# A change to a kernel

A Trainium2 kernel in raw Bass. Each change is traced through the code before it is run; then its result is given, and at the end why.

## The inputs

The reference program's inputs, by name, type and shape:

~~~text
x: float32 [4, 512, 128]
ctx_1024: float32 [4, 154, 128]
mask_Bx1xSxS2_if1: int32 [4, 1, 512, 154]
L0_xattn_w_sim: float32 [384]
L0_xattn_b_sim: float32 [1]
L0_xattn_W_qv: float32 [512, 128]
L0_xattn_b_qv: float32 [128]
L0_ffn_Wg: float32 [128, 8]
L0_ffn_bg: float32 [8]
L0_ffn_W0: float32 [8, 128, 512]
L0_ffn_b0: float32 [8, 512]
L0_ffn_W1: float32 [8, 128, 512]
L0_ffn_b1: float32 [8, 512]
L0_ffn_W2: float32 [8, 512, 128]
L0_ffn_b2: float32 [8, 128]
L1_xattn_Wv: float32 [8, 8]
L1_xattn_Wk: float32 [8, 8]
L1_xattn_Wq: float32 [8, 8]
L1_xattn_Wo: float32 [128, 128]
L1_xattn_bo: float32 [128]
L1_ffn_wg: float32 [128, 8]
L1_ffn_W1: float32 [8, 128, 512]
L1_ffn_b1: float32 [8, 512]
L1_ffn_W2: float32 [8, 512, 128]
L1_ffn_b2: float32 [8, 128]
L2_xattn_ln_gamma: float32 [128]
L2_xattn_ln_beta: float32 [128]
L2_xattn_w_q: float32 [128, 1024]
L2_xattn_w_kv: float32 [128, 2048]
L2_xattn_w_out: float32 [1024, 128]
L2_xattn_b_out: float32 [128]
L2_xattn_gate: float32 [1]
L2_ffn_wg: float32 [128, 8]
L2_ffn_w1: float32 [8, 128, 256]
L2_ffn_w2: float32 [8, 256, 128]
L3_xattn_w_q: float32 [128, 1024]
L3_xattn_w_k: float32 [128, 1024]
L3_xattn_w_v: float32 [128, 1024]
L3_xattn_w_o: float32 [1024, 128]
L3_ffn_W_router: float32 [128, 8]
L3_ffn_b_router: float32 [8]
L3_ffn_W1: float32 [8, 128, 512]
L3_ffn_b1: float32 [8, 512]
L3_ffn_W2: float32 [8, 512, 128]
L3_ffn_b2: float32 [8, 128]
~~~

## The kernel

This version passes the check below. Parts that the changes do not touch are left out, as marked.

~~~python
import math
import concourse.bass as bass
from concourse import mybir
from contextlib import ExitStack
def xattn_moe_stack(nc, t, out):
    F32, F32R, BF16 = mybir.dt.float32, mybir.dt.float32r, mybir.dt.bfloat16
    U32, I32 = mybir.dt.uint32, mybir.dt.int32
    ALU, ACT, AX = mybir.AluOpType, mybir.ActivationFunctionType, mybir.AxisListType
    B, S, D = t["x"].shape
    SK = t["ctx_1024"].shape[1]
    P = 128
    TB = S // P
# ... lines 13 to 21 left out
    NEX = 4
# ... lines 23 to 51 left out
    SMALL = [None, [("g", 0), ("rank", 0), ("g", 1), ("rank", 1), ("g", 2), ("rank", 2), ("g", 3), ("rank", 3)]]
# ... lines 53 to 56 left out
    NST = B * 4
    PREPS = 13
    SPOT = (0, 2, 3, 4, 5, 6, 7, 8, 9, 10, 11, 12, 13)
# ... lines 60 to 67 stand in the diff
        names = [("prep", g, i) for g in range(2) for i in range(PREPS)] + [("x", 0)]
        for st in range(NST):
            def spot(k):
                return [("prep", st // B + 1, SPOT.index(4 * (st % B) + k))] if B <= st < NST - B and 4 * (st % B) + k in SPOT else []
            def behind(at):
                return BEHIND.get((st, at), [])
            late, later = 0 < st, 2 <= st
            names += [("pt", st - 1, 1)] * late + spot(0) + spot(1) + behind("A") + [("pt", st - 1, 2)] * late
            names += [("pt", st - 1, 3)] * late + [("y", st - 2)] * later + [("pt", st - 1, 4)] * late + spot(2) + behind("C")
            names += spot(3) + behind("D") + [("pt", st, 0)]
        names += ENDING
        place = {name: r for r, name in enumerate(names)}
        by_act = [name[0] in ("t", "x") or name[0] == "pt" and name[2] in (0, 2, 4) for name in names]
        copied = [name[0] == "prep" and name[2] in (0, 1) + tuple(range(4, 12)) for name in names]
        return place, by_act, copied
# ... lines 83 to 95 stand in the diff
    RING = [None, ring1(), ring(2), ring(3)]
    PLACE, BY_ACT, COPIED = RING[2]
# ... lines 98 to 104 left out
    BANK = [None] + [banks(sorted(RING[l][0], key=RING[l][0].get)) for l in (1, 2, 3)]
# ... lines 106 to 110 left out
    with ExitStack() as ctx:
        def sb(name, shape, dt=F32):
            return ctx.enter_context(nc.sbuf_tensor(name, shape, dt))
# ... lines 114 to 117 left out
        def over(name, shape, dt, offset):
            return nc.alloc_sbuf_tensor_at(name, shape, dt, offset=offset), offset + -(-4 * math.prod(shape[1:]) // 32) * 32
# ... lines 120 to 132 left out
        ident = sb("ident", [P, P])
# ... lines 134 to 140 left out
        ctxT = sb("ctxT", [P, B * SK + 8])
# ... lines 142 to 144 left out
        row_any = sb("row_any", [P, NT])
        row_neg = sb("row_neg", [P, NT])
# ... lines 147 to 153 stand in the diff
        gate = sb("gate", [P, 1])
        tgate = sb("tgate", [P, 1])
# ... lines 156 to 168 left out
        wP = [sb(f"wP{n}", [P, 4 * P]) for n in range(3)]
# ... lines 170 to 190 left out
        pt_at = here()
        pt_room = sb("pt_room", [P, 8, S])
        pt_s = [over(f"pt_s{c}", [P, S], F32, pt_at + 2048 * c)[0] for c in range(4)]
        oT_s = [[over(f"oT_s{j}{n}", [P, S], F32R, pt_at + 2048 * (4 + 2 * j + n))[0] for n in range(2)] for j in range(2)]
        kp, at_ = [], arena_at
        for u in range(2):
            kp.append([])
            for n in range(2):
                w, at_ = over(f"kp{u}{n}", [P, 4, B * SK], F32R, at_)
                kp[u].append(w)
        vv_at, vr_at = [], []
        m_hl, wqT, wkT, wo_hl, vv, vr, pp = [], [], [], [[], []], [], [], []
        for n in range(2):
            w, at_ = over(f"m_hl{n}", [P, 4, P], F32R, at_)
            m_hl.append(w)
            w, at_ = over(f"wqT{n}", [P, 2, P], F32R, at_)
            wqT.append(w)
            w, at_ = over(f"wkT{n}", [P, 4, P], F32R, at_)
            wkT.append(w)
        for u in range(2):
            for n in range(2):
                w, at_ = over(f"wo_hl{u}{n}", [P, 2, P], F32R, at_)
                wo_hl[u].append(w)
            vv_at.append(at_)
            w, at_ = over(f"vv{u}", [P, B, 4 * 64], F32, at_)
            vv.append(w)
            vr_at.append(at_)
            w, at_ = over(f"vr{u}", [P, B, 64], F32, at_)
            vr.append(w)
            w, at_ = over(f"pp{u}", [P, TB, 5, P], F32, at_)
            pp.append(w)
        w, at_ = over("pt_s4", [P, S], F32, at_)
        pt_s.append(w)
        kz1 = [at(f"kz1{u}", [P, 4, B * SK], F32R, 16384 * u) for u in range(2)]
# ... lines 225 to 233 stand in the diff
        ex, at_ = over("ex", [P, NEX, 2, SK], F32, at_)
        nmx8 = sb("nmx8", [P, 8, 2])
        sm8 = sb("sm8", [P, 8, 2])
        rc1 = sb("rc1", [P, TB, 4])
# ... lines 238 to 267 left out
        xg = over("xg", [P, 3 * E, XC], F32, pt_at)[0]
        xs = [over(f"xs{u}", [P, CAPACITY], F32, mask_at + 1312 * u)[0] for u in range(2)]
        y_s = [over(f"y_s{u}", [P, 3, D], F32, pt_at + 12480 + 1536 * u)[0] for u in range(2)]
# ... lines 271 to 286 left out
        at_ = pt_at + 2944
        def early(name, shape, dt=F32):
            nonlocal at_
            tensor, at_ = over(name, shape, dt, at_)
# ... lines 291 to 321 left out
        at_ = mask_at
        def table(name, shape, dt=F32):
            nonlocal at_
            tensor, at_ = over(name, shape, dt, at_)
# ... lines 326 to 343 left out
        at_ = arena_at + 93504
        def small(name, shape, dt=F32):
            nonlocal at_
            tensor, at_ = over(name, shape, dt, at_)
# ... lines 348 to 355 left out
        late = small("late", [P, NRUN])
# ... lines 357 to 371 left out
        ps = ctx.enter_context(nc.psum_tensor("ps", [P, 8, 512], F32))
# ... lines 373 to 412 left out
        n_full = sem("n_full"); n_hi = sem("n_hi"); n_fa = sem("n_fa"); n_fd = sem("n_fd")
# ... lines 414 to 443 left out
        def full(l, name):
            return n_full, before_ring(l, lambda r: len(r[0])) + RING[l][0][name] + 1
# ... lines 446 to 448 left out
        def drained(l, r):
            by = RING[l][1][r]
            return n_fa if by else n_fd, before_ring(l, lambda x: x[1].count(by)) + RING[l][1][:r + 1].count(by)
        def bank_of(l, name):
            return BANK[l][0][RING[l][0][name]]
# ... lines 454 to 504 left out
        def _(sp):
# ... lines 506 to 531 left out
            for n, name in enumerate(("L1_xattn_Wq", "L1_xattn_Wk", "L1_xattn_Wv")):
                for h in range(HEADS):
                    sp.dma_start(wP[n][dh * h:dh * h + dh, rows * h:rows * h + dh], t[name].rearrange("o d -> d o"), allow_slow_non_contiguous=True).then_inc(in_l1, 16)
            sp.dma_start(woP[:, 0, :], t["L1_xattn_Wo"]).then_inc(in_l1, 16)
            def raw_weights(l, groups):
# ... lines 537 to 543 left out
                for g in groups:
                    if l == 2 and g == 0:
                        sp.wait_ge(*full(1, ("q", NST - 1)))
                    if l == 3 and g < 2:
                        sp.wait_ge(*full(2, ("prep", g + 2, PREPS - 1)))
                        sp.wait_ge(n_wo, g + 3)
                    if g >= 2:
                        sp.wait_ge(*full(l, ("prep", g - 2, PREPS - 1)))
# ... lines 552 to 619 left out
            def routed():
                def weights(e):
                    u = e % 6
# ... lines 623 to 629 stand in the diff
                    sp.dma_start(w2_e[u][:, :, :], t["L1_ffn_W2"][e].rearrange("(c p) d -> p c d", p=P)).then_inc(k_w[u], 16)
                sp.wait_ge(k_blank, 1)
# ... lines 632 to 671 left out
        def _(pool):
# ... lines 673 to 677 left out
            pool.memset(ident[:, :], 0.0).then_inc(const_g, 1)
# ... lines 679 to 732 left out
            def attention0():
# ... lines 734 to 738 left out
                def normalise(b, h):
                    pool.wait_ge(z_rc, b + 1)
                    rows = weight[b % 2][:, 2 * h:2 * h + 2, :]
                    pool.tensor_tensor(rows, rows, rc0[:, TB * b + 2 * h:TB * b + 2 * h + 2].rearrange("p (n a) -> p n a", a=1).broadcast_to([P, 2, SK]), ALU.mult).then_inc(z_nr, 1)
# ... lines 743 to 814 left out
            def before_heads(l):
                if l == 2:
                    pool.wait_ge(k_yp, E)
                if l == 1:
# ... lines 819 to 826 stand in the diff
                            ins = pool.memset(pp[u][:, :, 4, :], 0.0)
                if l < 3:
# ... lines 829 to 847 left out
            def normalise_heads(l):
                def low_x(b):
                    pool.wait_ge(*drained(l, RING[l][0]["x", b]))
# ... lines 851 to 855 left out
                def normalise(st, m):
                    tt = 8 * st + m
                    pool.wait_ge(n_r, base(l - 1, 8 * NST) + tt + 1)
                    w, j = ex[:, tt % NEX, :, :], m // 4
                    r = rc8[:, tt % 8, :].rearrange("p (h a) -> p h a", a=1)
                    pool.tensor_tensor(pp[st % 2][:, m % 4, 2 * j:2 * j + 2, :], w[:, :, 0:P], r.broadcast_to([P, 2, P]), ALU.mult)
                    pool.tensor_tensor(pp[st % 2][:, m % 4, 4, :].rearrange("p (h c) -> p h c", h=4)[:, 2 * j:2 * j + 2, 0:SK - P],
                                       w[:, :, P:SK], r.broadcast_to([P, 2, SK - P]), ALU.mult).then_inc(n_z, 1)
                if l == 1:
# ... lines 865 to 876 left out
                    for st in range(NST):
                        if st >= 2:
                            pool.wait_ge(*full(l, ("pt", st - 2, 4)))
# ... lines 880 to 886 left out
                for st in range(NST):
# ... lines 888 to 903 left out
                    if st % B == 1 and st < NST - B:
                        if st >= 2:
                            pool.wait_ge(*full(l, ("y", st - 2)))
# ... lines 907 to 922 left out
        def _(act):
            def copy_(out_, in_, sem_, **kw):
                return act.activation(out_, in_, ACT.Identity, **kw).then_inc(sem_, 1)
            for m in range(2):
                act.wait_ge(ctxT_ps, m + 1)
                copy_(ctxT[:, m * 2 * SK:(m + 1) * 2 * SK], ps[:, m, 0:2 * SK], c_hi_ok)
                act.activation(c_hl[0][:, m * 2 * SK:(m + 1) * 2 * SK], ps[:, m, 0:2 * SK], ACT.Identity).then_inc(c_hi_ok, 1)
# ... lines 930 to 933 left out
            def xT_of(s, b):
# ... lines 935 to 937 left out
                act.activation(xnT[:, bsl(b)], bank, ACT.Identity, **how).then_inc(xT_ok, 1)
# ... lines 939 to 1021 left out
            def heads(l):
# ... lines 1023 to 1037 left out
                def copy_pt(st, c):
                    if 0 <= st < NST:
                        name = ("pt", st, c)
                        act.wait_ge(*full(l, name))
                        if c < 4:
                            wait(act, n_va, sides(l) + 2 * st - 1 + c // 2)
                        else:
                            wait(act, n_pv, sides(l) + 2 * st)
                        act.activation(pt_s[c][:, :], ps[:, bank_of(l, name), :], ACT.Identity).then_inc(n_fa, 1)
                def high_out(st, j):
                    if 0 <= st < NST:
                        if st == 0:
                            act.wait_ge(n_xl, base(l - 1, B) + 1)
                        act.wait_ge(n_pv, sides(l) + 2 * st + j + 1)
                        if st:
                            act.wait_ge(*full(l, ("y", st - 1)))
                        act.activation(oT_s[j][0][:, :], ps[:, 5 + j, :], ACT.Identity).then_inc(n_oh, 1)
                def turned_x(b):
                    act.wait_ge(*full(l, ("x", b)))
# ... lines 1057 to 1059 left out
                    act.activation(x_hi[:, bsl(b)], bank, ACT.Identity, **how).then_inc(n_fa, 1)
# ... lines 1061 to 1115 left out
            def heads1():
                l, s = 1, 2
                def prep1(g, i):
                    name = ("prep", g, i)
                    if i < 2:
                        act.wait_ge(*full(l, name))
                        act.activation(kz_hi1[i][:, :], ps[:, bank_of(l, name), 0:2 * SK], ACT.Identity).then_inc(n_hi, 1)
                def queries(st):
                    if st < NST:
                        name = ("q", st)
                        act.wait_ge(*full(l, name))
                        act.activation(q_hi1[st % 2][:, :], ps[:, bank_of(l, name), :], ACT.Identity).then_inc(n_hi, 1)
                def exps(st, m):
                    if st < NST:
                        tt = 8 * st + m
                        if m == 0 and st >= 2:
                            act.wait_ge(*full(l, ("pt", st - 2, 4)))
# ... lines 1133 to 1136 left out
                def copy_pt(st, c):
                    if 0 <= st < NST:
                        name = ("pt", st, c)
# ... lines 1140 to 1150 stand in the diff
                        ins = act.activation(y_second[:, n * D:(n + 1) * D], y_second[:, n * D:(n + 1) * D], ACT.Identity, scale=r_w[:, 1, n:n + 1])
                    ins.then_inc(s_a, 1)
                act.preload_act_table(ACT.Exp)
                act.wait_ge(*full(l, ("w", 0)))
                act.activation(wo1[:, :], ps[:, bank_of(l, ("w", 0)), 0:P], ACT.Identity).then_inc(n_fa, 1)
# ... lines 1156 to 1161 left out
                queries(0)
# ... lines 1163 to 1168 left out
                queries(1)
# ... lines 1170 to 1172 left out
                exps(0, 7)
                copy_pt(0, 0)
# ... lines 1175 to 1189 stand in the diff
                    exps(st, 6)
                    exps(st, 7)
                    copy_pt(st, 0)
# ... lines 1193 to 1195 left out
                def columns(e):
# ... lines 1197 to 1201 left out
                    act.activation(xs[e % 2][:, :], ps[:, e % 2, 0:CAPACITY], ACT.Identity).then_inc(k_x, 1)
                def gelus(e):
                    if e >= 2:
                        act.wait_ge(k_yp, e - 1)
                    for c in range(4):
                        a = 4 * e + c
# ... lines 1208 to 1217 stand in the diff
                likelihoods(1)
                tail_xT(l, 2)
# ... lines 1220 to 1238 left out
            def sorted_runs():
# ... lines 1240 to 1249 left out
                def columns(k):
                    act.wait_ge(s_xp, k + 1)
                    wait(act, s_h, 2 * (k - 1))
                    act.activation(xc_r[k % 2][:, 0:P * TALL[k]], ps[:, 4, 0:P * TALL[k]], ACT.Identity).then_inc(s_x, 1)
# ... lines 1254 to 1260 left out
                def turned(b):
                    act.wait_ge(*by_p("cps", b))
                    act.activation(cT[:, b, :], ps[0:TB * E, 6, b * P:(b + 1) * P], ACT.Identity).then_inc(s_a, 1)
# ... lines 1264 to 1270 left out
                def batch_exps(b):
                    act.wait_ge(z_bb, b + 1)
                    act.activation(nbmax[:, b:b + 1], ps[:, 1, 0:1], ACT.Identity).then_inc(z_nb, 1)
                    act.wait_ge(z_nb, b + 1)
                    act.activation(eb[:, tiles(b)], mx0b[:, tiles(b)], ACT.Exp, bias=nbmax[:, b:b + 1]).then_inc(z_eb, 1)
                def turned_weights(b, h):
                    act.wait_ge(z_t, 2 * b + h + 1)
                    wait(act, z_hq, 2 * (b - 1) + h + 1)
                    act.activation(weightT[h][:, :], ps[0:CK, 4, :], ACT.Identity).then_inc(z_pt, 1)
                def attended(b):
                    act.wait_ge(z_hq, 2 * b + 2)
                    wait(act, z_y, b - 1)
                    act.activation(hqT[b % 2][:, :], ps[:, 6, :], ACT.Identity).then_inc(z_hqc, 1)
# ... lines 1284 to 1321 left out
                act.activation(bias_r[:, :, :], ps[:, 7, 0:8 * NRUN].rearrange("p (c k) -> p c k", c=8), ACT.Identity).then_inc(s_a, 1)
# ... lines 1323 to 1344 left out
        def _(dve):
# ... lines 1346 to 1350 left out
            dve.wait_ge(const_g, 3)
            dve.tensor_copy(ones_r[:, :], ones[0:1, 0:CK])
# ... lines 1353 to 1359 stand in the diff
            link(dve.tensor_scalar(w2rep[:, :], ones[:, :], w_sim[:, 1:2], None, ALU.mult))
            for w in (gamma, beta):
# ... lines 1362 to 1414 left out
            def tail_sum(l, b):
                dve.wait_ge(*full(l, ("f", b)))
                if l == 1:
                    dve.wait_ge(p_add, B + 2 * (B - 1) + b + 1)
                dve.tensor_tensor(x_tok[:, tiles(b), :], x_tok[:, tiles(b), :],
                                  ps[:, bank_of(l, ("f", b)), :].rearrange("p (n d) -> p n d", n=TB), ALU.add).then_inc(n_fd, 1)
            def tail_statistics(l, b):
                dve.wait_ge(*drained(l, RING[l][0]["f", b]))
                statistics((2 * l + 1), b, x_tok)
            def tail_scale(l, b):
                scale((2 * l + 1), b, x_tok)
# ... lines 1426 to 1444 left out
            def low_context():
                dve.tensor_tensor(c_hl[1][:, :], ctxT[:, 0:B * SK], c_hl[0][:, :].bitcast(F32), ALU.subtract).then_inc(c_ok, 1)
            def prep(l, g, i):
# ... lines 1448 to 1452 left out
                else:
                    dve.wait_ge(*full(l, name))
# ... lines 1455 to 1470 left out
                ins.then_inc(n_fd, 1)
# ... lines 1472 to 1522 left out
                link(dve.tensor_tensor(t_["full"][:, :, :, :], counts.rearrange("p (a e k) -> p a e k", a=1, k=1).broadcast_to([P, 2, E, 8]),
                                       step_r[:, :, :].rearrange("p a (e k) -> p a e k", e=1).broadcast_to([P, 2, E, 8]), ALU.is_gt))
                link(dve.tensor_reduce(sizes[:, :, :], t_["full"][:, :, :, :], AX.X, ALU.add))
                link(dve.tensor_tensor(sizes[:, 1, :], sizes[:, 1, :], sizes[:, 0, :], ALU.subtract))
                link(dve.tensor_tensor(t_["before"][:, :, :], t_["tri"][:, :, :], sizes[:, :, :].rearrange("p (c a) e -> p c (a e)", c=1).broadcast_to([P, ITEMS + 1, ITEMS]), ALU.mult))
                link(dve.tensor_reduce(begin[:, :], t_["before"][:, :, :], AX.X, ALU.add))
# ... lines 1529 to 1643 left out
            def heads1():
# ... lines 1645 to 1657 left out
                def prep1(g, i):
                    name = ("prep", g, i)
                    u, bank = g % 2, bank_of(l, name)
                    if i < 2:
# ... lines 1662 to 1664 left out
                        for h in range(4):
                            r = slice(32 * h, 32 * h + 32)
                            ins = dve.scalar_tensor_tensor(out=kz1[u][r, h, i * 2 * SK:(i + 1) * 2 * SK], in0=kz_hi1[i][r, :].bitcast(F32),
# ... lines 1668 to 1678 stand in the diff
                        name = ("q", st)
                        dve.wait_ge(*high_done(l, name))
                        dve.scalar_tensor_tensor(out=q_pk1[st % 2][:, :], in0=q_hi1[st % 2][:, :].bitcast(F32), scalar=neg_lo[:, 0:1],
                                                 in1=ps[:, bank_of(l, name), :], op0=ALU.mult, op1=ALU.add).then_inc(n_fd, 1)
                def maxima(st, m):
                    tt = 8 * st + m
                    if st < NST:
                        dve.wait_ge(n_s, tt + 1)
                        dve.tensor_reduce(nmx8[:, tt % 8, :], ps[:, tt % 3, 0:2 * SK].rearrange("p (h s) -> p h s", h=2),
                                          AX.X, ALU.max, negate=True).then_inc(n_m, 1)
                def copy_pt(st, c):
                    if 0 <= st < NST:
                        name = ("pt", st, c)
                        dve.wait_ge(*full(l, name))
                        wait(dve, n_va, st)
                        dve.tensor_copy(pt_s[c][:, :], ps[:, bank_of(l, name), :]).then_inc(n_fd, 1)
# ... lines 1695 to 1705 stand in the diff
                prep1(0, 3)
                for i in range(4):
# ... lines 1708 to 1713 left out
                queries(0)
                maxima(0, 0)
                maxima(0, 1)
                scale(2, 2, x_tok, True)
                normal_first(3)
                maxima(0, 2)
                maxima(0, 3)
                maxima(0, 4)
                queries(1)
                maxima(0, 5)
                scale(2, 3, x_tok, True)
                maxima(0, 6)
                maxima(0, 7)
                for st in range(1, NST):
# ... lines 1728 to 1757 stand in the diff
                tail_scale(l, 2)
                tail_sum(l, 3)
                nearest(1)
                slots(1)
                tail_statistics(l, 3)
                nearest(2)
                tail_scale(l, 3)
# ... lines 1765 to 1781 left out
            def heads(l):
# ... lines 1783 to 1788 left out
                def maxima(st, m):
                    tt = 8 * st + m
                    if st < NST:
                        dve.wait_ge(n_s, base(l, 8 * NST) + tt + 1)
                        dve.tensor_reduce(nmx8[:, tt % 8, :], ps[:, tt % 3, 0:2 * SK].rearrange("p (h s) -> p h s", h=2),
                                          AX.X, ALU.max, negate=True).then_inc(n_m, 1)
                    if 0 < tt <= 8 * NST:
                        dve.wait_ge(n_e, base(l, 8 * NST) + tt)
                        wait(dve, n_z, base(l - 1, 8 * NST) + tt - 8)
                        dve.reciprocal(rc8[:, (tt - 1) % 8, :], sm8[:, (tt - 1) % 8, :]).then_inc(n_r, 1)
                def copy_pt(st, c):
                    if 0 <= st < NST:
                        name = ("pt", st, c)
                        dve.wait_ge(*full(l, name))
                        wait(dve, n_va, sides(l) + 2 * st - 1 + c // 2)
                        dve.tensor_copy(pt_s[c][:, :], ps[:, bank_of(l, name), :]).then_inc(n_fd, 1)
# ... lines 1805 to 1808 left out
                def add_up(st):
                    if 0 <= st < NST:
                        g, b = ORDER[st]
                        cols = bsl(b)
                        dve.wait_ge(*full(l, ("y", st)))
                        if st >= B:
                            dve.wait_ge(*drained(l, RING[l][0]["y", max(x for x in range(st) if ORDER[x][1] == b)]))
# ... lines 1816 to 1820 left out
                        ins.then_inc(n_fd, 1)
                        if l == 2 and st == LAST[b]:
                            dve.wait_ge(gate_ok, 1)
                            dve.wait_ge(*drained(l, RING[l][0]["y", st]))
# ... lines 1825 to 2147 left out
        def _(pe):
# ... lines 2149 to 2175 left out
            def tail_sum(l, b, *ready):
                wait(pe, *held_by(l, ("f", b)))
                pe.wait_ge(*ready)
                for k in range(TB):
                    last = pe.transpose(ps[:, bank_of(l, ("f", b)), k * P:(k + 1) * P], acc[:, b * S + k * P:b * S + (k + 1) * P], ident[:, :])
                last.then_inc(n_full, 1)
# ... lines 2182 to 2200 left out
            def rank(l, b):
                wait(pe, *held_by(l, ("rk", b)))
                pe.wait_ge(q_oh, B * (l - 2) + b + 1)
                at_ = ps[:, bank_of(l, ("rk", b)), 0:TB * E].rearrange("p (n e) -> p n e", e=E)
                mm(at_, tri[:, :], both[:, tiles(b), :], start=True, stop=False)
                for k in range(TB - 1):
                    mm(at_[:, k + 1:TB, :], ones[:, :], both[:, b * TB + k:b * TB + k + 1, :].broadcast_to([P, TB - 1 - k, E]), start=False, stop=False)
                mm(at_, ones[:, :], total[:, b:b + 1, :].broadcast_to([P, TB, E]), start=False, stop=True).then_inc(n_full, 1)
# ... lines 2209 to 2312 left out
            def heads(l):
                def slot(name):
                    return slot_of(l, name)
# ... lines 2316 to 2332 left out
                def transposes(st, c):
# ... lines 2334 to 2339 left out
                    last.then_inc(n_full, 1)
                def values(st, j):
# ... lines 2342 to 2344 left out
                    pe.wait_ge(*drained(l, RING[l][0]["pt", st, 2 * j]))
                    pe.wait_ge(*drained(l, RING[l][0]["pt", st, 2 * j + 1]))
                    pe.wait_ge(*drained(l, RING[l][0]["prep", g, 3]))
# ... lines 2348 to 2352 left out
                def rest_values(st):
# ... lines 2354 to 2356 left out
                    pe.wait_ge(*drained(l, RING[l][0]["pt", st, 4]))
                    pe.wait_ge(*drained(l, RING[l][0]["prep", g, 12]))
                    for i in range(2):
                        for j in range(2):
                            h = 2 * j + i
                            r = slice(32 * h, 32 * h + 32)
                            last = mm(ps[64 * i:64 * i + 64, 5 + j, :], vr[g % 2][r, b, :], pt_s[4][r, :], start=False, stop=True,
                                      tile_position=(32 * h, 64 * i))
                            if i:
                                last.then_inc(n_pv, 1)
                def project(st):
                    if not 0 <= st < NST:
                        return
                    g = ORDER[st][0]
                    bank = slot(("y", st))
                    pe.wait_ge(n_ol, outs(l) + 2 * st + 2)
                    pe.wait_ge(n_wo, base(l - 1, 4) + g + 1)
                    for j in range(2):
                        last = product(ps[:, bank, :], [w[:, j, :] for w in wo_hl[g % 2]], [w[:, :] for w in oT_s[j]], first=(j == 0), last=(j == 1))
                    last.then_inc(n_full, 1)
                def turned_x(b):
# ... lines 2378 to 2381 left out
                    last.then_inc(n_full, 1)
# ... lines 2383 to 2421 left out
                rank(l, 0)
# ... lines 2423 to 2426 left out
                project(st - 1)
                transposes(st, 2)
                tail_sum(l, 2, *summed(l, 2))
                values(st, 1)
                rest_values(st)
                rank(l, 1)
                project(st)
                tail_sum(l, 3, *summed(l, 3))
                tail_xT(l, 2)
                logits(l, 2)
                rank(l, 2)
# ... lines 2438 to 2440 left out
                rank(l, 3)
                if l == 2:
                    for i in range(PREPS):
                        prep(3, 0, i)
                    for bank in RB:
                        pe.wait_ge(*drained(3, max(RING[3][0]["prep", 0, i] for i in range(PREPS) if bank_of(3, ("prep", 0, i)) == bank)))
                region(l)
            def heads1():
                l, s = 1, 2
                def slot(name):
                    wait(pe, *held_by(l, name))
                    return bank_of(l, name)
                def prep1(g, i):
# ... lines 2454 to 2467 stand in the diff
                        bank = slot(("q", st))
                        g, b = st // B, st % B
                        if g == 0:
                            pe.wait_ge(xT_ok, B * s + b + 1)
                        mm(ps[:, bank, :], wP[0][:, g * P:(g + 1) * P], xnT[:, bsl(b)], start=True, stop=True).then_inc(n_full, 1)
                def scores(st, m):
# ... lines 2474 to 2477 left out
                    if m == 0:
                        pe.wait_ge(*drained(l, RING[l][0]["q", st]))
                        pe.wait_ge(*drained(l, RING[l][0]["prep", g, 1]))
                    wait(pe, n_e, tt - 2)
                    keys = slice(b * SK, (b + 1) * SK)
# ... lines 2483 to 2485 left out
                def transposes(st, c):
# ... lines 2487 to 2492 left out
                    bank = slot(("pt", st, c))
                    for k in range(TB):
                        keys = pe1[st % 2][:, k, c, 0:P] if c < 4 else pr1[st % 2][:, k, :, :].rearrange("p h c -> p (h c)")
                        last = pe.transpose(ps[:, bank, k * P:(k + 1) * P], keys, ident[:, :])
                    last.then_inc(n_full, 1)
                def values(st):
# ... lines 2499 to 2501 left out
                    for c in range(4):
                        pe.wait_ge(*drained(l, RING[l][0]["pt", st, c]))
                    pe.wait_ge(*drained(l, RING[l][0]["prep", g, 2]))
                    wait(pe, n_on, st - 1)
# ... lines 2506 to 2514 stand in the diff
                        return
# ... lines 2516 to 2535 stand in the diff
                pe.wait_ge(l1_rep, 1)
                pe.wait_ge(mb_ok, B)
# ... lines 2538 to 2545 left out
                queries(0)
# ... lines 2547 to 2552 left out
                queries(1)
# ... lines 2554 to 2559 left out
                for st in range(1, NST):
                    scores(st, 0)
                    rest_values(st - 2)
                    transposes(st - 1, 1)
                    scores(st, 1)
# ... lines 2565 to 2578 stand in the diff
                    transposes(st - 1, 4)
                    scores(st, 6)
                    transposes(st, 0)
                    scores(st, 7)
                st = NST - 1
                def logits1(b):
                    pe.wait_ge(*small_free(l, ("g", b)))
                    pe.wait_ge(*drained(l, RING[l][0]["t", b]))
                    for k in range(b * TB, (b + 1) * TB):
                        last = mm(ps[:, 0, k * E:(k + 1) * E], xnT[:, k * P:(k + 1) * P], wg[:, l, :], start=True, stop=True)
                    last.then_inc(k_lg, 1)
                def rank(b):
                    pe.wait_ge(k_oh, 2 * b + 2)
                    pe.wait_ge(*small_free(l, ("rank", b)))
                    at_ = ps[:, 0, P + b * TB * E:P + (b + 1) * TB * E].rearrange("p (n e) -> p n e", e=E)
                    mm(at_, tri[:, :], oh[:, 0, tiles(b), :], start=True, stop=False)
                    for k in range(TB - 1):
                        mm(at_[:, k + 1:TB, :], ones[:, :], oh[:, 0, b * TB + k:b * TB + k + 1, :].broadcast_to([P, TB - 1 - k, E]), start=False, stop=False)
                    mm(at_, ones[:, :], cum[:, b:b + 1, :].broadcast_to([P, TB, E]), start=False, stop=True).then_inc(k_rank, 1)
                def columns(e):
# ... lines 2599 to 2601 left out
                    for k in range(3):
                        r = min(P, CAPACITY - k * P)
                        last = pe.transpose(ps[:, e % 2, k * P:k * P + r], xg[0:r, 3 * e + k, 0:D], ident[0:r, 0:r])
# ... lines 2605 to 2614 left out
                def down1(e):
# ... lines 2616 to 2621 left out
                        for c in range(4):
                            last = mm(ps[0:r, 5 + u, k * P:(k + 1) * P], h_s[u][:, c, k * P:k * P + r], w2_e[e % 6][:, c, :], start=(c == 0), stop=(c == 3))
# ... lines 2624 to 2644 stand in the diff
                tail_xT(l, 3)
                rank(2)
                prep(2, 0, 0)
                logits1(3)
                prep(2, 0, 1)
                prep(2, 0, 2)
                rank(3)
# ... lines 2652 to 2662 left out
                for bank in RB:
                    names = [name for name in RING[2][0] if name[0] == "prep" and name[1] == 0 and bank_of(2, name) == bank]
                    pe.wait_ge(*drained(2, RING[2][0][names[-1]]))
# ... lines 2666 to 2674 left out
            def sorted_runs():
                def similarities(b):
                    keys = slice(b * SK, (b + 1) * SK)
# ... lines 2678 to 2734 left out
                def rank(b):
                    pe.wait_ge(*by_v("oh", b))
                    pe.wait_ge(*routed_before("rank", b))
                    at_ = ps[:, 5, P + b * TB * E:P + (b + 1) * TB * E].rearrange("p (n e) -> p n e", e=E)
                    mm(at_, tri[:, :], both[:, tiles(b), :], start=True, stop=False)
                    for k in range(TB - 1):
                        mm(at_[:, k + 1:TB, :], ones[:, :], both[:, b * TB + k:b * TB + k + 1, :].broadcast_to([P, TB - 1 - k, E]), start=False, stop=False)
                    mm(at_, ones[:, :], total[:, b:b + 1, :].broadcast_to([P, TB, E]), start=False, stop=True).then_inc(s_p, 1)
# ... lines 2743 to 2890 left out
~~~

## The check

Each version is built for the chip and then run in the instruction-level simulator with its race detector on. The run must end, and the outputs must be finite and agree with the reference within bounds. A version can fail by a data race, a semaphore race, a deadlock, NaN or inf, wrong values, a read of memory that it has not written, or a refusal by the build. The simulator fills memory that was never written with NaN and refuses most reads of bytes that still belong to an earlier tile. The race detector takes semaphore waits and drains, with what follows from them, as order. Queue order serves between TensorE's matmuls and transposes, except in the row-tile case below; on another engine it does not order a compute instruction's write after an earlier compute instruction's read, whatever the distance. It also counts as data races, when nothing orders them, two engines on one PSUM bank and 32-partition quadrant, reads included; two matmuls from different row tiles of one tiling mode into one bank and quadrant; and two Pool instructions in which different Q7 cores both read or both write the same 16 partitions, the cores being counted from each operand's start partition. A wait on an engine's compute instruction covers its earlier compute instructions. Most reads of SBUF or PSUM bytes last written under another tensor's name are refused, padding included.

## Change 1, to the kernel above

~~~diff
--- before.py
+++ after.py
@@ -60,8 +60,8 @@
     ORDER = [(g, b) for g in range(2) for b in range(B)] + [(2, 0), (2, 1), (3, 0), (3, 1), (2, 2), (3, 2), (2, 3), (3, 3)]
     LAST = [max(st for st in range(NST) if ORDER[st][1] == b) for b in range(B)]
     BEHIND = {(0, "A"): [("x", 1)], (0, "C"): [("x", 2)], (2, "A"): [("x", 3)], (13, "A"): [("f", 0)], (14, "A"): [("f", 1)], (14, "D"): [("t", 0)], (15, "A"): [("lg", 0)], (15, "D"): [("t", 1)]}
-    BEHIND1 = {(14, "C"): [("o", 0)], (15, "A"): [("f", 0)], (15, "C"): [("o", 1)]}
-    TAIL = [("pt", NST - 1, 1), ("f", 1), ("pt", NST - 1, 3), ("pt", NST - 1, 2), ("o", 2), ("pt", NST - 1, 4), ("t", 0), ("f", 2), ("t", 1), ("o", 3), ("f", 3), ("t", 2), ("t", 3)]
+    BEHIND1 = {(15, "A"): [("u", 0)], (15, "C"): [("f", 0)]}
+    TAIL = [("pt", NST - 1, 1), ("u", 1), ("pt", NST - 1, 3), ("pt", NST - 1, 2), ("o", NST - 2), ("f", 1), ("pt", NST - 1, 4), ("t", 0), ("u", 2), ("f", 2), ("o", NST - 1), ("t", 1), ("u", 3), ("f", 3), ("t", 2), ("t", 3)]
     ENDING = [("pt", NST - 1, 1), ("rk", 0), ("pt", NST - 1, 4), ("pt", NST - 1, 3), ("lg", 1), ("y", NST - 2), ("pt", NST - 1, 2), ("f", 2), ("rk", 1), ("y", NST - 1), ("f", 3), ("t", 2),
               ("lg", 2), ("rk", 2), ("t", 3), ("lg", 3), ("rk", 3)]
     def ring(l):
@@ -83,13 +83,13 @@
     def ring1():
         names = [("w", 0)] + [("prep", g, i) for g in range(2) for i in range(4)] + [("q", 0)]
         for st in range(NST):
-            late = 0 < st
+            late, later = 0 < st, 2 <= st
             names += [("pt", st - 1, 1)] * late + [("prep", st // B + 1, st % B)] * (B <= st < NST - B) + BEHIND1.get((st, "A"), [])
-            names += [("pt", st - 1, 2), ("pt", st - 1, 3)] * late + BEHIND1.get((st, "C"), [])
+            names += [("pt", st - 1, 2), ("pt", st - 1, 3)] * late + [("o", st - 2)] * later + BEHIND1.get((st, "C"), [])
             names += [("q", st + 1)] * (st + 1 < NST) + [("pt", st - 1, 4)] * late + [("pt", st, 0)]
         names += TAIL
         place = {name: r for r, name in enumerate(names)}
-        by_act = [name[0] in ("w", "o", "t") or name[0] == "pt" and name[2] in (0, 2, 4) for name in names]
+        by_act = [name[0] in ("w", "u", "t") or name[0] == "pt" and name[2] in (0, 2, 4) for name in names]
         copied = [name[0] == "q" or name[0] == "prep" and name[2] < 2 for name in names]
         return place, by_act, copied
     RB = (3, 4, 7)
@@ -147,7 +147,6 @@
         w_sim = sb("w_sim", [P, 3])
         b_sim = sb("b_sim", [P, 1])
         bo1 = sb("bo1", [P, D])
-        blk = sb("blk", [P, 4])
         gamma = sb("gamma", [P, 1])
         beta = sb("beta", [P, 1])
         bo2 = sb("bo2", [P, 1])
@@ -225,9 +224,10 @@
         kz_hi1 = [at(f"kz_hi1{u}", [P, 2 * SK], F32R, 9856 + 1248 * u) for u in range(2)]
         q_hi1 = [at(f"q_hi1{u}", [P, S], F32R, 26240 + 4096 * u) for u in range(2)]
         q_pk1 = [at(f"q_pk1{u}", [P, S], F32R, 28288 + 4096 * u) for u in range(2)]
-        vv1 = [over(f"vv1{u}", [P, B, 4, 9], F32, vv_at[u])[0] for u in range(2)]
-        vr1 = [over(f"vr1{u}", [P, B, 4, 9], F32, vr_at[u])[0] for u in range(2)]
+        vv1 = [over(f"vv1{u}", [P, B, 4, 32], F32, vv_at[u])[0] for u in range(2)]
+        vr1 = [over(f"vr1{u}", [P, B, 32], F32, vr_at[u])[0] for u in range(2)]
         oT1 = [over(f"oT1{u}", [P, S], F32, pt_at + 2048 * (4 + u))[0] for u in range(2)]
+        uT1 = [over(f"uT1{u}", [P, S], F32, pt_at + 2048 * (6 + u))[0] for u in range(2)]
         pe1 = [at(f"pe1{u}", [P, TB, 4, SK], F32, (56832, 74240)[u]) for u in range(2)]
         pr1 = [at(f"pr1{u}", [P, TB, 4, 32], F32, (44544, 67072)[u]) for u in range(2)]
         wo1 = at("wo1", [P, P], F32, 49664)
@@ -623,7 +623,7 @@
                     if e < 2:
                         sp.wait_ge(s_yp, NRUN)
                     elif e < 6:
-                        sp.wait_ge(n_on, NST)
+                        sp.wait_ge(*full(1, ("u", B - 1)))
                     else:
                         sp.wait_ge(k_yp, e - 5)
                     sp.dma_start(w1_e[u][:, :], t["L1_ffn_W1"][e]).then_inc(k_w[u], 16)
@@ -819,8 +819,8 @@
                     for u in range(2):
                         pool.memset(kz1[u][:, :, :].bitcast(F32), 0.0)
                         pool.memset(pr1[u][:, :, :, SK - P:], 0.0)
-                        pool.memset(vv1[u][:, :, :, 8:9], 1.0)
-                        ins = pool.tensor_copy(vr1[u][:, :, :, 8:9], blk[:, :].rearrange("p (a h c) -> p a h c", a=1, c=1).broadcast_to([P, B, 4, 1]))
+                        pool.memset(vv1[u][:, :, :, :], 1.0)
+                        ins = pool.memset(vr1[u][:, :, :], 1.0)
                 else:
                     if l == 2:
                         for u in range(2):
@@ -1140,11 +1140,17 @@
                         act.wait_ge(*full(l, name))
                         wait(act, n_pv if c == 4 else n_va, st)
                         act.activation(pt_s[c][:, :], ps[:, bank_of(l, name), :], ACT.Identity).then_inc(n_fa, 1)
+                def out(st):
+                    if 0 <= st < NST:
+                        act.wait_ge(n_pv, st + 1)
+                        if st >= 2:
+                            act.wait_ge(*full(l, ("o", st - 2)))
+                        act.activation(oT1[st % 2][:, :], ps[:, 5 + st % 2, :], ACT.Identity).then_inc(n_on, 1)
                 def turned_out(b):
-                    act.wait_ge(*full(l, ("o", b)))
+                    act.wait_ge(*full(l, ("u", b)))
                     if b >= 2:
                         act.wait_ge(*full(l, ("f", b - 2)))
-                    act.activation(oT1[b % 2][:, :], ps[:, bank_of(l, ("o", b)), :], ACT.Identity).then_inc(n_fa, 1)
+                    act.activation(uT1[b % 2][:, :], ps[:, bank_of(l, ("u", b)), :], ACT.Identity).then_inc(n_fa, 1)
                 def second_share(b):
                     act.wait_ge(y_in[b], 32)
                     for n in range(b * TB, (b + 1) * TB):
@@ -1175,15 +1181,16 @@
                 xT_of(s, 3)
                 for st in range(1, NST):
                     exps(st, 0)
+                    out(st - 2)
                     exps(st, 1)
                     if B <= st < NST - B:
                         prep1(st // B + 1, st % B)
+                    if st == 15:
+                        turned_out(0)
                     exps(st, 2)
                     copy_pt(st - 1, 2)
                     exps(st, 3)
                     exps(st, 4)
-                    if st >= 14:
-                        turned_out(st - 14)
                     queries(st + 1)
                     exps(st, 5)
                     copy_pt(st - 1, 4)
@@ -1208,10 +1215,13 @@
                         act.wait_ge(k_h, a + 1)
                         act.activation(h_s[e % 2][:, c, :], ps[:, (2, 3, 4, 7)[c], 0:CAPACITY], ACT.Gelu,
                                        bias=biasT[:, FFN[1]["b1_at"] + a:FFN[1]["b1_at"] + a + 1]).then_inc(k_a, 1)
+                out(NST - 2)
+                turned_out(1)
                 copy_pt(NST - 1, 2)
-                turned_out(2)
                 copy_pt(NST - 1, 4)
                 tail_xT(l, 0)
+                turned_out(2)
+                out(NST - 1)
                 tail_xT(l, 1)
                 likelihoods(0)
                 turned_out(3)
@@ -1353,7 +1363,6 @@
             dve.tensor_copy(ident_bf[:, :], ident[:, :])
             for n, bit in enumerate((3, 4)):
                 link(dve.tensor_scalar(rep_i[:, n:n + 1], rep_i[:, n:n + 1], bit, 1, ALU.logical_shift_right, ALU.bitwise_and))
-            dve.tensor_reduce(blk[:, :], ident[:, :].rearrange("p (h c) -> p h c", h=4), AX.X, ALU.add)
             link(dve.tensor_copy(neg_lo[:, :], rep_i[:, :]))
             link(dve.tensor_scalar(neg_lo[:, :], neg_lo[:, :], -1.0, None, ALU.mult))
             dve.wait_ge(in_vec, 16 * 9)
@@ -1668,11 +1677,10 @@
                                                            scalar=neg_lo[r, 1:2], in1=ps[r, bank, 0:2 * SK], op0=ALU.mult, op1=ALU.add)
                     else:
                         dve.wait_ge(*full(l, name))
-                        rows = ps[:, bank, 0:P].rearrange("p (b h c) -> p b h c", b=B, h=4)
                         if i == 2:
-                            ins = dve.tensor_copy(vv1[u][:, :, :, 0:8], rows)
+                            ins = dve.tensor_copy(vv1[u][:, :, :, 0:8], ps[:, bank, 0:P].rearrange("p (b h c) -> p b h c", b=B, h=4))
                         else:
-                            ins = dve.tensor_tensor(vr1[u][:, :, :, 0:8], rows, blk[:, :].rearrange("p (a h c) -> p a h c", a=1, c=1).broadcast_to([P, B, 4, 8]), ALU.mult)
+                            ins = dve.tensor_copy(vr1[u][:, :, 0:8], ps[:, bank, 0:B * 8].rearrange("p (b c) -> p b c", b=B))
                     ins.then_inc(n_fd, 1)
                 def queries(st):
                     if st < NST:
@@ -1695,11 +1703,11 @@
                 def normalise(st):
                     if 0 <= st < NST:
                         g, b = st // B, st % B
-                        dve.wait_ge(n_pv, st + 1)
-                        rows = ps[:, 5 + st % 2, 0:TB * 36].rearrange("p (k h c) -> p k h c", k=TB, h=4)
+                        dve.wait_ge(*full(l, ("o", st)))
+                        rows = ps[:, bank_of(l, ("o", st)), :].rearrange("p (k h c) -> p k h c", k=TB, h=4)
                         link(dve.reciprocal(rc1[:, :, :].rearrange("p k (h c) -> p k h c", c=1), rows[:, :, :, 8:9]))
                         dve.tensor_tensor(acc[:, bsl(b)].rearrange("p (k g h c) -> p k g h c", k=TB, g=4, h=4)[:, :, g, :, :], rows[:, :, :, 0:8],
-                                          rc1[:, :, :].rearrange("p k (h c) -> p k h c", c=1).broadcast_to([P, TB, 4, 8]), ALU.mult).then_inc(n_on, 1)
+                                          rc1[:, :, :].rearrange("p k (h c) -> p k h c", c=1).broadcast_to([P, TB, 4, 8]), ALU.mult).then_inc(n_fd, 1)
                 prep1(0, 0)
                 prep1(0, 1)
                 prep1(0, 2)
@@ -1728,30 +1736,29 @@
                     maxima(st, 0)
                     copy_pt(st - 1, 1)
                     maxima(st, 1)
-                    normalise(st - 2)
                     maxima(st, 2)
                     if B <= st < NST - B:
                         prep1(st // B + 1, st % B)
                     maxima(st, 3)
+                    copy_pt(st - 1, 3)
+                    maxima(st, 4)
+                    normalise(st - 2)
+                    maxima(st, 5)
+                    queries(st + 1)
+                    maxima(st, 6)
                     if st == 15:
                         tail_sum(l, 0)
-                    copy_pt(st - 1, 3)
-                    maxima(st, 4)
-                    maxima(st, 5)
-                    queries(st + 1)
-                    if st == 15:
-                        tail_statistics(l, 0)
-                    maxima(st, 6)
                     maxima(st, 7)
                 copy_pt(NST - 1, 1)
+                tail_statistics(l, 0)
+                copy_pt(NST - 1, 3)
                 normalise(NST - 2)
                 tail_sum(l, 1)
-                copy_pt(NST - 1, 3)
                 tail_scale(l, 0)
                 tail_statistics(l, 1)
                 tail_sum(l, 2)
+                tail_scale(l, 1)
                 tail_statistics(l, 2)
-                tail_scale(l, 1)
                 normalise(NST - 1)
                 nearest(0)
                 slots(0)
@@ -2454,14 +2461,15 @@
                     bank, gs = slot(("prep", g, i)), slice(g * P, (g + 1) * P)
                     if i < 2:
                         last = mm(ps[:, bank, 0:2 * SK], wP[1][:, gs], ctxT[:, i * 2 * SK:(i + 1) * 2 * SK], start=True, stop=True)
-                    else:
+                    elif i == 2:
                         w = wP[2][:, gs].rearrange("p (h c) -> p h c", h=4)[:, :, 0:8]
                         for b in range(B):
-                            if i == 2:
-                                last = mm(ps[:, bank, b * 32:(b + 1) * 32].rearrange("p (h c) -> p h c", h=4), ctxT[:, b * SK:b * SK + P], w, start=True, stop=True)
-                            else:
-                                for h in range(4):
-                                    last = mm(ps[32 * h:32 * h + 32, bank, b * 32:(b + 1) * 32].rearrange("p (h c) -> p h c", h=4), ctxT[:, b * SK + P:b * SK + P + 32], w, start=True, stop=True)
+                            last = mm(ps[:, bank, b * 32:(b + 1) * 32].rearrange("p (h c) -> p h c", h=4), ctxT[:, b * SK:b * SK + P], w, start=True, stop=True)
+                    else:
+                        for h in range(4):
+                            for b in range(B):
+                                last = mm(ps[32 * h:32 * h + 32, bank, b * 8:(b + 1) * 8], ctxT[:, b * SK + P:b * SK + P + 32],
+                                          wP[2][:, g * P + 32 * h:g * P + 32 * h + 8], start=True, stop=True)
                     last.then_inc(n_full, 1)
                 def queries(st):
                     if st < NST:
@@ -2506,9 +2514,7 @@
                     if st == 0:
                         pe.wait_ge(xT_ok, B * s + B)
                     for h in range(4):
-                        for k in range(TB):
-                            at_ = 36 * k + 9 * h
-                            last = mm(ps[:, 5 + st % 2, at_:at_ + 9], pt_s[h][:, k * P:(k + 1) * P], vv1[g % 2][:, b, h, :], start=(h == 0 and k == 0), stop=False)
+                        last = mm(ps[32 * h:32 * h + 32, 5 + st % 2, :], vv1[g % 2][:, b, h, :], pt_s[h][:, :], start=True, stop=False)
                     last.then_inc(n_va, 1)
                 def rest_values(st):
                     if not 0 <= st < NST:
@@ -2516,20 +2522,29 @@
                     g, b = st // B, st % B
                     pe.wait_ge(*drained(l, RING[l][0]["pt", st, 4]))
                     pe.wait_ge(*drained(l, RING[l][0]["prep", g, 3]))
+                    for h in range(4):
+                        r = slice(32 * h, 32 * h + 32)
+                        last = mm(ps[r, 5 + st % 2, :], vr1[g % 2][r, b, :], pt_s[4][r, :], start=False, stop=True, tile_position=(32 * h, 32 * h))
+                    last.then_inc(n_pv, 1)
+                def out(st):
+                    if not 0 <= st < NST:
+                        return
+                    bank = slot(("o", st))
+                    pe.wait_ge(n_on, st + 1)
                     for k in range(TB):
-                        last = mm(ps[:, 5 + st % 2, 36 * k:36 * (k + 1)], pt_s[4][:, k * P:(k + 1) * P], vr1[g % 2][:, b, :, :].rearrange("p h c -> p (h c)"), start=False, stop=(k == TB - 1))
-                    last.then_inc(n_pv, 1)
+                        last = pe.transpose(ps[:, bank, k * P:(k + 1) * P], oT1[st % 2][:, k * P:(k + 1) * P], ident[:, :])
+                    last.then_inc(n_full, 1)
                 def turned_out(b):
-                    bank = slot(("o", b))
-                    pe.wait_ge(n_on, NST - B + b + 1)
+                    bank = slot(("u", b))
+                    pe.wait_ge(*drained(l, RING[l][0]["o", NST - B + b]))
                     for k in range(TB):
                         last = pe.transpose(ps[:, bank, k * P:(k + 1) * P], acc[:, b * S + k * P:b * S + (k + 1) * P], ident[:, :])
                     last.then_inc(n_full, 1)
                 def project(b):
                     bank = slot(("f", b))
-                    pe.wait_ge(*drained(l, RING[l][0]["o", b]))
+                    pe.wait_ge(*drained(l, RING[l][0]["u", b]))
                     for k in range(TB):
-                        last = mm(ps[:, bank, k * P:(k + 1) * P], oT1[b % 2][:, k * P:(k + 1) * P], wo1[:, :], start=True, stop=True)
+                        last = mm(ps[:, bank, k * P:(k + 1) * P], uT1[b % 2][:, k * P:(k + 1) * P], wo1[:, :], start=True, stop=True)
                     last.then_inc(n_full, 1)
                 pe.wait_ge(in_l1, 16 * (3 * HEADS + 1 + 2 + TB))
                 pe.transpose(ps[:, slot(("w", 0)), 0:P], woP[:, 0, :], ident[:, :]).then_inc(n_full, 1)
@@ -2565,14 +2580,15 @@
                     if B <= st < NST - B:
                         prep1(st // B + 1, st % B)
                     if st == 15:
-                        project(0)
+                        turned_out(0)
                     scores(st, 2)
                     transposes(st - 1, 2)
                     scores(st, 3)
                     transposes(st - 1, 3)
                     scores(st, 4)
-                    if st >= 14:
-                        turned_out(st - 14)
+                    out(st - 2)
+                    if st == 15:
+                        project(0)
                     queries(st + 1)
                     scores(st, 5)
                     values(st - 1)
@@ -2624,21 +2640,24 @@
                     last.then_inc(k_yp, 1)
                 transposes(st, 1)
                 rest_values(NST - 2)
-                project(1)
+                turned_out(1)
                 transposes(st, 3)
                 transposes(st, 2)
-                turned_out(2)
+                out(NST - 2)
+                project(1)
                 values(st)
                 transposes(st, 4)
                 tail_xT(l, 0)
-                project(2)
+                turned_out(2)
                 rest_values(NST - 1)
                 logits1(0)
+                project(2)
+                out(NST - 1)
                 tail_xT(l, 1)
+                rank(0)
                 turned_out(3)
-                rank(0)
+                logits1(1)
                 project(3)
-                logits1(1)
                 rank(1)
                 tail_xT(l, 2)
                 logits1(2)
~~~

### Trace

1. Hunks in order.
 - Ring tables: names `u` are added, and `o` becomes one per `st`.
 - `ring1`: `("o", st - 2)` enters each step, and `u` drains on ACT while `o` drains on DVE.
 - `blk` is removed.
 - `vv1` becomes [P,B,4,32], `vr1` [P,B,32], and `uT1` is new at pt_at+12288.
 - SP: `w1_e` for e 2..5 waits on full `u` 3.
 - Pool: memsets to 1.0 of all of `vv1` and `vr1`.
 - ACT: new `out(st)` from bank 5+st%2 to `oT1`, incrementing `n_on`; `turned_out` goes to `uT1`; calls move.
 - DVE: the `blk` reduce goes; `prep1` i=3 becomes a copy; `normalise` reads the ring bank and increments `n_fd`; calls move.
 - PE: `prep1` i=3, `values` and `rest_values` change, `out` is new, `turned_out` and `project` are renamed, and calls move.

2. Sizes and addresses. `kz_hi1` at 9856 equals 4·4·SK·4·4 with B=4 and SK=154, so 26 keys are left over. `wo1` at 49664 matches the arena sum, so vv_at[0]=51712 and vr_at[0]=55808. The new `vv1[0]` takes 2048 bytes, to 53760, inside `vv`'s 4096. `vr1[0]` takes 512, to 56320, before `pe1[0]` at 56832. For u=1, 69120..71168 and 73216..73728 lie before 74240. No overlap.

3. Arithmetic. `values` writes `ps[32 * h:32 * h + 32, 5 + st % 2, :]` from a [128,32] stationary: rows 0..7 are values, and 8..31 are key sums. `rest_values` adds `vr1[g % 2][r, b, :]` against `pt_s[4][r, :]`. Partition 32h+c of `pt_s[4]` is head h, key c, and the pads are zero by `pool.memset(pr1[u][:, :, :, SK - P:], 0.0)`, so ones in `vr1` add nothing there. `prep1` i=3 puts head h on partitions 32h with columns b·8..b·8+8, and DVE copies 32 columns as (b c). After the transpose the columns are (h c) with c=32, and `rows[:, :, :, 8:9]` is the sum. The numbers agree.

4. PSUM bits and tiles. Each `values` matmul has start=True on its own quadrant; the Trainium skill's PSUM page says the clear covers the bank in the written quadrants only. So heads do not clear one another, and `rest_values` accumulates. Its four row tiles, at `tile_position=(32 * h, 32 * h)`, write four different quadrants, so no two row tiles of one mode meet. The full-row `values` followed by a 32-row accumulate is another tiling mode; PE matmuls complete in program order, as the skill's TensorE page states.

5. Does the wider memset race with DVE? It used to touch column 8 only; now it also covers 0:8, which DVE's `prep1` writes. PE runs `pe.wait_ge(l1_rep, 1)` after `w` and before any prep, and DVE waits for full prep. The line that increments for `ins` is left out. The same order already has to serve `kz1`, memset earlier by the same Pool block and overwritten by DVE for both u; nothing printed separates the two.

6. Ring order against issue, middle step st=6.
 - Ring: pt(5,1), prep(2,2), pt(5,2), pt(5,3), o4, q7, pt(5,4), pt(6,0). PE issues these in that order.
 - DVE: copy 1, prep, copy 3, `normalise(4)`, `queries(7)`: matches.
 - ACT: pt2, pt4, pt0: matches.
 - At st=15: pt1, u0, pt2, pt3, o13, f0, pt4, pt(15,0). ACT has u0 before pt2; DVE has pt3, o13, f0. Both match.

7. The tail. PE: pt1, u1, pt3, pt2, o14, f1, pt4, t0, u2, f2, o15, t1, u3, f3, t2, t3, equal to `TAIL`. ACT: u1, pt2, pt4, t0, u2, t1, u3, then t2. DVE: pt1, pt3, o14, f1, f2, o15, f3. The drained counts therefore name the right instruction.

8. Can it deadlock? `banks()` is left out; rotation over three banks is taken as the case to test.
 - st=15: o13 reuses u0's bank, and ACT drains u0 before `exps(15, 2)`. pt(15,0) reuses o13's, and `normalise(13)` follows `maxima(15, 4)`; PE issued o13 after `scores(15, 4)`.
 - Tail: o14 needs u1 drained. ACT first does `out(14)`, needing `n_pv` 15, which PE gives before u1. t0 needs o14; u2 needs f1, summed after `normalise(14)`. `out(15)` needs `n_on` 16, and ACT's copy needs `rest_values(15)`, issued earlier.
 - `rank(0)` needs DVE `slots(0)`, which follows `normalise(15)`, whose o15 is issued before `rank(0)`. u3 and f3 come after it, and DVE's `tail_sum(l, 3)` follows `slots(0)`. ACT's `likelihoods(0)` has `logits1(0)` already issued.
 No cycle appears.

9. Buffer reuse. `values(st)` waits `n_on` ≥ st-1, now ACT's read of the same bank for st-2: closed. ACT's `oT1[st % 2]` write waits `full(l, ("o", st - 2))`, the transposes that read it. `uT1[b % 2]` waits full f b-2. `pt_s[4]` keeps its `n_pv` wait; `pt_s` 0..3 keep `n_va`.

10. Is `rc1` rewritten over an unordered read? `normalise(st)` waits full o st. By then PE has waited on DVE work after `normalise(st-1)`: for st=6, drained q8, which follows `normalise(5)` on DVE. For st=14, under the rotation, pt(15,0)'s slot waits o13's drain. For st=15, `turned_out(2)` waits drained o14. Ordered.

11. u b waits the drain of o 12+b; a wait on an engine's compute instruction covers its earlier compute instructions, so all four groups are in. `acc` is not rewritten afterwards in the printed layer-1 lines.

12. `uT1` overlaps `y_s` (12480 on) and possibly the end of `xg`. Their writers' waits are left out; the data flow behind the experts passes `rank(3)`, issued after `project(3)`. `oT1`, now written from st=2, follows layer 0 through xT and scores. `prep1(2,2)` rewrites `vv1[0]` at st=6, after `values(3)` at step 4; `vr1[0]` at st=7, after `rest_values(3)` at step 5.

13. Remaining items. SP's later wait on u 3 depends on no expert weight, and every `values` precedes it on PE. No printed line still reads `blk`. The local name `out` is used as a keyword only in the other printed layer-1 lines. ACT and DVE reads of PSUM and the full fp32 transposes are legal operands.

14. Weighing: no fault follows from the printed lines. The riskiest new access is the full `vv1` memset beside DVE's copy, with the memset's increment unseen. Next is ACT's read of banks 5 and 6, closed by `wait(pe, n_on, st - 1)`. The forecast is that the check passes.

Verdict before the run: it passes the check (chance of passing: 80 in 100).

### Result

The version passed the check. It also gave the right result on a Trainium2 chip.

## Why change 1 passed

A near version deadlocked:

~~~text
DeadlockException: Deadlock detected!
simulate(): machine quiescent with 9 timeline(s) still parked — deadlock:
  Core 0: DVE waits for PE, PE waits for DVE.
  Core 0: DVE is stuck at I-8290 (EventSemaphore, just before kernel.py:1428): n_full (Sem238) is 138 and must be >= 139. PE I-13997 (Matmult, kernel.py:2547) would add 1, but comes 9 instructions after I-13987, where PE is stuck; 338 more instructions would add to it.
  Core 0: PE is stuck at I-13987 (EventSemaphore, just before kernel.py:2604): k_kr (Sem203) is 0 and must be >= 1. DVE I-8297 (TensorTensor, kernel.py:1631) would add 1, but comes 4 instructions after I-8290, where DVE is stuck; 3 more instructions would add to it.
[cut]
~~~

From that version to this one:

~~~diff
--- before.py
+++ after.py
@@ -1762,7 +1762,7 @@
                 normalise(NST - 1)
                 nearest(0)
-                tail_sum(l, 3)
                 slots(0)
                 tail_scale(l, 2)
+                tail_sum(l, 3)
                 nearest(1)
                 slots(1)
~~~

The tightest place is the layer-1 tail, where PE and DVE wait on each other. PE issues `rank(0)`, `turned_out(3)`, `logits1(1)`, `project(3)`. `logits1(1)` first runs `pe.wait_ge(*small_free(l, ("g", b)))`, and `SMALL` puts `("g", 1)` right after `("rank", 0)`. `project(3)` supplies the full count that `tail_sum(l, 3)` awaits through `dve.wait_ge(*full(l, ("f", b)))`.

The passing DVE order is `nearest(0)`, `slots(0)`, `tail_scale(l, 2)`, `tail_sum(l, 3)`. `slots(0)` therefore runs before DVE stops for f 3, and PE can get past `logits1(1)`.

The near version put `tail_sum(l, 3)` before `slots(0)`. DVE I-8290 needed `n_full` 139, which PE I-13997 would have raised. PE stood at I-13987, which needed `k_kr` 1, and DVE I-8297 would have raised that, 4 instructions behind I-8290. That increment is likely in `slots(0)`, whose body is left out, as is `small_free`.

The rule comes from the code and the message: each queue stops at an unmet wait, so no increment may stand behind a wait that needs it. The change itself moved `logits1(1)` ahead of `project(3)`. The former PE order with the near DVE order was not run. The passing version also gave the right result on a chip.

The trace in hindsight. The forecast was right. Step 8 decided it: it notes that "DVE's `tail_sum(l, 3)` follows `slots(0)`", the very order the near version broke.

Its reason is false, though: "`rank(0)` needs DVE `slots(0)`". The near run stopped DVE before `slots(0)`, yet PE had passed `rank(0)` and was held on `k_kr`, by line position in `logits1(1)`. That wait is missing from the trace.

Step 2's "4·4·SK·4·4" is false: 9856 is 4·4·SK·4, with SK = 154.

Steps 8 and 10 rest partly on an assumed bank rotation, steps 5 and 12 on left-out increments and waits. The pass settles those doubts for the simulator.

To carry over. When calls are reordered on two engines that feed each other, list for each wait the increment that meets it, waits inside helpers such as `logits1` included, and check that no such increment stands behind a wait on the other engine that depends on it.
